# A change to a kernel

A Trainium2 kernel in Tile for eight cores. Each change is traced through the code before it is run; then its result is given, and at the end why.

## The inputs

From the reference program:

~~~python
kernel_name = 'mk_seq_preln_d1_jaxref_r8_a8c573'
_drawn_inputs = setup_float32
def setup_float32(seed: int=0):
    np.random.seed(seed)
    _w = jnp.asarray
    def _L0_attn_setup():
        import jax, jax.numpy as jnp
        import numpy as np
        B, T, E, H = (2, 256, 128, 16)
        D = E // H
        key = jax.random.key(0)
        k = jax.random.split(key, 6)
        return {'x': jax.random.normal(k[0], (B, T, E), dtype=jnp.float32), 'w_att_val': jax.random.normal(k[1], (H, D, D), dtype=jnp.float32) * (6.0 / D) ** 0.5, 'wv_w': jax.random.normal(k[2], (E, E), dtype=jnp.float32) * E ** (-0.5), 'wv_b': jnp.zeros((E,), dtype=jnp.float32), 'out_w': jax.random.normal(k[3], (E, E), dtype=jnp.float32) * E ** (-0.5), 'out_b': jnp.zeros((E,), dtype=jnp.float32)}
    _L0_attn_in = _L0_attn_setup()
    def _L0_ffn_setup():
        import jax, jax.numpy as jnp
        import numpy as np
        B, T, C, E, K, CAP, H = (8, 256, 128, 8, 2, 512, 512)
        key = jax.random.key(0)
        ks = jax.random.split(key, 6)
        s = 0.02
        return {'x': jax.random.normal(ks[0], (B, T, C), jnp.float32), 'rw1': s * jax.random.normal(ks[1], (C, H), jnp.float32), 'rb1': jnp.zeros((H,), jnp.float32), 'rw2': s * jax.random.normal(ks[2], (H, E), jnp.float32), 'rb2': jnp.zeros((E,), jnp.float32), 'ew1': s * jax.random.normal(ks[3], (E, C, H), jnp.float32), 'eb1': jnp.zeros((E, H), jnp.float32), 'ew2': s * jax.random.normal(ks[4], (E, H, C), jnp.float32), 'eb2': jnp.zeros((E, C), jnp.float32)}
    _L0_ffn_in = _L0_ffn_setup()
    _d = {'L0_attn_x': _L0_attn_in['x'], 'L0_attn_w_att_val': _L0_attn_in['w_att_val'], 'L0_attn_wv_w': _L0_attn_in['wv_w'], 'L0_attn_wv_b': _L0_attn_in['wv_b'], 'L0_attn_out_w': _L0_attn_in['out_w'], 'L0_attn_out_b': _L0_attn_in['out_b'], 'L0_ffn_rw1': _L0_ffn_in['rw1'], 'L0_ffn_rb1': _L0_ffn_in['rb1'], 'L0_ffn_rw2': _L0_ffn_in['rw2'], 'L0_ffn_rb2': _L0_ffn_in['rb2'], 'L0_ffn_ew1': _L0_ffn_in['ew1'], 'L0_ffn_eb1': _L0_ffn_in['eb1'], 'L0_ffn_ew2': _L0_ffn_in['ew2'], 'L0_ffn_eb2': _L0_ffn_in['eb2']}
    _x0 = _d['L0_attn_x']
    _d['L0_attn_x'] = jax.random.normal(jax.random.fold_in(jax.random.key(0), 1), (8, 512, 128), dtype=_x0.dtype)
    del _x0
    return _d
def setup_float32(seed=0):
    import zlib
    import numpy as np
    out = dict(_drawn_inputs(seed))
    spreads = {'L0_attn_wv_b': (0.0, 0.1),
     'L0_attn_out_b': (0.0, 0.1),
     'L0_ffn_rb1': (0.0, 0.1),
     'L0_ffn_rb2': (0.0, 0.1),
     'L0_ffn_eb1': (0.0, 0.757),
     'L0_ffn_eb2': (0.0, 0.1)}
    factors = {'L0_ffn_ew1': 2.693}
    for name, (base, spread) in spreads.items():
        noise = np.random.default_rng([zlib.crc32(name.encode()), seed]).standard_normal(out[name].shape)
        drawn = base * np.exp(spread * noise) if base else spread * noise
        out[name] = jnp.asarray(drawn.astype(out[name].dtype))
    for name, factor in factors.items():
        out[name] = (out[name] * factor).astype(out[name].dtype)
    return out
def setup_inputs():
    return {k: jnp.asarray(v).astype(jnp.bfloat16) for k, v in setup_float32(0).items()}
~~~

## The kernel

This version passes the check below.

~~~python
import numpy as np
import ml_dtypes
import concourse.bass as bass
import concourse.tile as tile
from concourse import mybir
from concourse.replica_groups import get_dma_mask_from_physical
from concourse.libnrt import CoreAddress, logical_to_physical_core_id
BF = mybir.dt.bfloat16
F32 = mybir.dt.float32
AF = mybir.ActivationFunctionType
OP = mybir.AluOpType
PSUM = bass.MemoryType.PSUM
def input_shard_spec():
    return {"L0_attn_x": (("core_a", "core_b", "hbm"), None, None)}
def kernel(tc, ins, outs):
    nc = tc.nc
    out = outs[0]
    x_d = ins["L0_attn_x"]
    NCH, NH, D, E, NE, HID = 4, 16, 8, 128, 8, 512
    cmat = np.zeros((128, 256), np.float32)
    cmat[:, 0:128] = np.eye(128)
    cmat[:, 128:256] = np.triu(np.ones((128, 128)), 1)
    cmat_d = nc.inline_tensor(cmat.astype(ml_dtypes.bfloat16), name="cmat")
    rk = np.zeros((8, 8, 128), np.float32)
    for p in range(8):
        rk[p, :p, :] = 1.0
    rk_d = nc.inline_tensor(rk, name="rankmask")
    SCALE = 1.0 / float(np.sqrt(8.0))
    groups = [list(range(8))]
    with (
        tc.tile_pool(name="const", bufs=1) as cp,
        tc.tile_pool(name="pp", bufs=8) as pp,
        tc.tile_pool(name="hp", bufs=4) as hp,
        tc.tile_pool(name="wk", bufs=2) as wk,
        tc.tile_pool(name="sc", bufs=5, space=PSUM) as scp,
        tc.tile_pool(name="zp", bufs=1, space=PSUM) as zp,
        tc.tile_pool(name="mp", bufs=1, space=PSUM) as mp,
        tc.tile_pool(name="op", bufs=1, space=PSUM) as op_,
    ):
        xt = cp.tile([128, NCH, E], BF, name="xt")
        cm = cp.tile([128, 256], BF, name="cm")
        wbd = cp.tile([128, 4, 128], BF, name="wbd")
        wvn = cp.tile([128, 128], BF, name="wvn")
        won = cp.tile([128, 128], BF, name="won")
        wvb = cp.tile([128, 1], BF, name="wvb")
        outb = cp.tile([1, 128], BF, name="outb")
        rb2b = cp.tile([128, NE], BF, name="rb2b")
        wraw = cp.tile([128, 9, HID], BF, name="wraw")
        wlast = cp.tile([128, 9, HID], BF, name="wlast")
        w1 = cp.tile([128, 9, HID], BF, name="w1")
        w2 = cp.tile([128, NE, 4, E], BF, name="w2")
        rw2 = cp.tile([128, 4, NE], BF, name="rw2")
        b2b = cp.tile([128, NE, E], BF, name="b2b")
        rmask = cp.tile([8, 128], F32, name="rmask")
        ident, tri = cm[:, 0:128], cm[:, 128:256]
        rw1_d, ew1_d = ins["L0_ffn_rw1"], ins["L0_ffn_ew1"]
        xpad = cp.tile([128, NCH, NH, 32], BF, name="xpad")
        nc.gpsimd.memset(wbd[:].bitcast(mybir.dt.uint32), 0)
        nc.gpsimd.memset(xpad[:].bitcast(mybir.dt.uint32), 0)
        nc.gpsimd.memset(xpad[:, :, :, 8:9], 1.0)
        nc.sync.dma_start(out=xt[:], in_=x_d.rearrange("b (p c) e -> p (b c) e", c=NCH))
        nc.scalar.dma_start(out=cm[:], in_=cmat_d[:])
        nc.scalar.dma_start(out=wvn[:], in_=ins["L0_attn_wv_w"][:, :])
        watt = ins["L0_attn_w_att_val"].rearrange("(g j) d e -> j d g e", j=4)
        for j in range(4):
            nc.sync.dma_start(out=wbd[32 * j:32 * j + 8, :, 32 * j:32 * j + 8], in_=watt[j])
        nc.sync.dma_start(out=won[:], in_=ins["L0_attn_out_w"][:, :])
        nc.sync.dma_start(out=wvb[:], in_=ins["L0_attn_wv_b"].rearrange("(p o) -> p o", o=1))
        nc.sync.dma_start(out=outb[:], in_=ins["L0_attn_out_b"].rearrange("(o e) -> o e", o=1))
        nc.sync.dma_start(out=wraw[:, 0, :], in_=rw1_d[:, :])
        nc.sync.dma_start(out=wlast[:, 0, :], in_=rw1_d[127:128, :].broadcast_to([128, HID]))
        nc.sync.dma_start(out=wraw[:, 1:9, :], in_=ew1_d.rearrange("e c h -> c e h"))
        nc.sync.dma_start(
            out=wlast[:, 1:9, :],
            in_=ew1_d[:, 127:128, :].rearrange("e c h -> c e h").broadcast_to([128, NE, HID]),
        )
        nc.sync.dma_start(out=rw2[:], in_=ins["L0_ffn_rw2"].rearrange("(j p) e -> p j e", p=128))
        nc.sync.dma_start(
            out=rb2b[:], in_=ins["L0_ffn_rb2"].rearrange("(o e) -> o e", o=1).broadcast_to([128, NE]))
        nc.sync.dma_start(out=w2[:], in_=ins["L0_ffn_ew2"].rearrange("e (j p) c -> p e j c", p=128))
        nc.sync.dma_start(
            out=b2b[:],
            in_=ins["L0_ffn_eb2"].rearrange("(o e) c -> o e c", o=1).broadcast_to([128, NE, E]),
        )
        pid = nc.sync.partition_id()
        nc.sync.dma_start(out=rmask[:], in_=rk_d[bass.ds(pid, 1)].rearrange("o r m -> (o r) m"))
        cnt_sb = cp.tile([1, 8], F32, name="cnt_sb")
        cnt_all = cp.tile([8, 8], F32, name="cnt_all")
        mine = [cp.tile([128, E], BF, name=f"mine{c}") for c in range(NCH)]
        fin = [cp.tile([128, 8, E], BF, name=f"fin{c}") for c in range(NCH)]
        dgs = [cp.tile([128, NE, 128], BF, name=f"dg{c}") for c in range(NCH)]
        ones_row = cp.tile([1, 128], BF, name="ones_row")
        ones_col = cp.tile([128, 1], BF, name="ones_col")
        eps = cp.tile([128, 1], F32, name="eps")
        vaug = cp.tile([128, NCH, NH, 9], BF, name="vaug")
        x2 = [cp.tile([128, 128], BF, name=f"x2_{i}") for i in range(2)]
        nc.vector.memset(eps[:], 1e-5)
        nc.vector.memset(ones_row[:], 1.0)
        nc.vector.memset(ones_col[:], 1.0)
        nc.gpsimd.memset(vaug[:, :, :, 8:9], 1.0)
        for i in range(2):
            nc.gpsimd.memset(x2[i][:, 127:128], 1.0)
        nc.scalar.preload_act_table_set("natural_log_exp_and_others")
        with tc.collective(replica_groups=groups, sems=5, shared_outs=[cnt_all[:]] + [f[:] for f in fin]) as cc, tc.manual_schedule():
            s_cnt, *s_fin = cc.sems
            st = wk.tile([128, NCH, 6], F32, name="st")
            mv = wk.tile([128, NCH, 2], F32, name="mv")
            for c in range(NCH):
                nc.vector.bn_stats(out=st[:, c, :], in_=xt[:, c, :])
            for c in range(NCH):
                nc.vector.bn_aggr(out=mv[:, c, :], in_=st[:, c, :])
            lnv = wk.tile([128, NCH], F32, name="lnv")
            rstd = wk.tile([128, NCH], F32, name="rstd")
            nc.scalar.activation(lnv[:], mv[:, :, 1], AF.Ln, bias=eps[:])
            nc.scalar.activation(rstd[:], lnv[:], AF.Exp, scale=-0.5)
            xn = cp.tile([128, NCH, E], BF, name="xn")
            for c in range(NCH):
                nc.vector.tensor_scalar(
                    out=xpad[:, c, :, 0:8], in0=xt[:, c, :].rearrange("p (h d) -> p h d", d=8),
                    scalar1=mv[:, c, 0:1], scalar2=rstd[:, c:c + 1], op0=OP.subtract, op1=OP.mult,
                )
            def norm_x(c):
                nc.vector.tensor_scalar(
                    out=xn[:, c, :], in0=xt[:, c, :], scalar1=mv[:, c, 0:1], scalar2=rstd[:, c:c + 1],
                    op0=OP.subtract, op1=OP.mult,
                )
            xg = cp.tile([128, 4, 512], BF, name="xg")
            xw = cp.tile([128, 4, 512], BF, name="xw")
            wvT = cp.tile([128, 128], BF, name="wvT")
            woT = cp.tile([128, 128], BF, name="woT")
            xT = cp.tile([128, 512], BF, name="xT")
            xres = cp.tile([128, NCH, E], F32, name="xres")
            cb = cp.tile([128, 128], F32, name="cb")
            x1 = cp.tile([128, NCH, E], F32, name="x1")
            x2T = cp.tile([128, NCH, 128], BF, name="x2T")
            yall = cp.tile([128, NCH, NE, E], BF, name="yall")
            mask = cp.tile([128, NCH, NE], BF, name="mask")
            gate = cp.tile([128, NCH, NE], F32, name="gate")
            ob = op_.tile([128, 512], F32, name="o")
            o_r = ob[:, 0:144].rearrange("p (h d) -> p h d", d=9)
            hop_a = ob[:, 144:208].bitcast(BF)
            hop_b = ob[:, 256:384]
            hop_c = ob[:, 384:392]
            def group_t(g, t):
                for c in range(NCH):
                    nc.tensor.transpose(t[:, 128 * c:128 * c + 128], xpad[:, c, 4 * g:4 * g + 4, :], ident)
                nc.vector.tensor_copy(out=xg[:, g, :], in_=t)
            def xw_chunk(c, g0, g1, pool, name, act):
                t = pool.tile([128, 4, 128], F32, name=name)
                for g in range(g0, g1):
                    nc.tensor.matmul(
                        t[:, g, :], lhsT=wbd[:, g, :], rhs=xg[:, g, 128 * c:128 * c + 128], start=True, stop=True)
                gs, cs = slice(g0, g1), slice(128 * c, 128 * c + 128)
                if act:
                    nc.scalar.activation(xw[:, gs, cs], t[:, gs, :], AF.Copy)
                else:
                    nc.vector.tensor_copy(out=xw[:, gs, cs], in_=t[:, gs, :])
            pss, pts = {}, {}
            def burst(p):
                c, g = divmod(p, 4)
                for j in range(4):
                    pss[4 * p + j] = scp.tile([128, 4, 128], F32, name="s")
                for js in ((0, 0), (1, 0), (2, 0), (0, 1), (1, 1), (2, 1), (0, 2), (1, 2), (2, 2), (3, 0),
                           (0, 3), (1, 3), (2, 3), (3, 1), (3, 2), (3, 3)):
                    j, s = js
                    nc.tensor.matmul(
                        pss[4 * p + j][:, s, :],
                        lhsT=xg[32 * j:32 * j + 32, g, 128 * s:128 * s + 128],
                        rhs=xw[32 * j:32 * j + 32, g, 128 * c:128 * c + 128],
                        start=True, stop=True,
                    )
            def expo(m):
                pt = pts[m] = pp.tile([128, 4, 128], BF, name="p")
                nc.scalar.activation(pt[:], pss.pop(m)[:], AF.Exp, scale=SCALE)
            def pv(m):
                h = m % 16
                pt = pts.pop(m)
                for s in range(4):
                    nc.tensor.matmul(
                        o_r[:, h, :], lhsT=pt[:, s, :], rhs=vaug[:, s, h, :], start=(s == 0), stop=(s == 3))
            def post(c):
                rz = wk.tile([128, NH, 1], F32, name="rz")
                nc.vector.reciprocal(out=rz[:], in_=o_r[:, :, 8:9])
                on = wk.tile([128, NH, 8], BF, name="on")
                nc.vector.tensor_tensor(out=on[:], in0=o_r[:, :, 0:8], in1=rz[:].broadcast_to([128, NH, 8]), op=OP.mult)
                yield
                nc.tensor.transpose(hop_a, on[:].rearrange("p h d -> p (h d)"), ident)
                oT = wk.tile([128, 128], BF, name="oT")
                nc.vector.tensor_copy(out=oT[:], in_=hop_a)
                yield
                nc.tensor.matmul(hop_b, lhsT=oT[:], rhs=woT[:], start=True, stop=True)
                nc.vector.tensor_tensor(out=x1[:, c, :], in0=hop_b, in1=xres[:, c, :], op=OP.add)
                st2 = wk.tile([128, 6], F32, name="st2")
                mv2 = wk.tile([128, 2], F32, name="mv2")
                nc.vector.bn_stats(out=st2[:], in_=x1[:, c, :])
                nc.vector.bn_aggr(out=mv2[:], in_=st2[:])
                yield
                l2 = wk.tile([128, 1], F32, name="l2")
                r2 = wk.tile([128, 1], F32, name="r2")
                nc.scalar.activation(l2[:], mv2[:, 1:2], AF.Ln, bias=eps[:])
                nc.scalar.activation(r2[:], l2[:], AF.Exp, scale=-0.5)
                xx = x2[c % 2]
                nc.vector.tensor_scalar(
                    out=xx[:, 0:127], in0=x1[:, c, 0:127], scalar1=mv2[:, 0:1], scalar2=r2[:],
                    op0=OP.subtract, op1=OP.mult,
                )
                yield
                nc.tensor.transpose(hop_a, xx[:], ident)
                nc.vector.tensor_copy(out=x2T[:, c, :], in_=hop_a)
                yield
                z = scp.tile([128, 4, 128], F32, name="s") if c == 3 else zp.tile([128, 4, 128], F32, name="z")
                for j in range(4):
                    nc.tensor.matmul(z[:, j, :], lhsT=w1[:, 0, 128 * j:128 * j + 128], rhs=x2T[:, c, :], start=True, stop=True)
                hr = wk.tile([128, 4, 128], BF, name="hr")
                nc.vector.tensor_scalar(out=hr[:], in0=z[:], scalar1=0.0, scalar2=None, op0=OP.max)
                yield
                for j in range(4):
                    nc.tensor.matmul(hop_c, lhsT=hr[:, j, :], rhs=rw2[:, j, :], start=(j == 0), stop=(j == 3))
                ls = wk.tile([128, 8], F32, name="ls")
                nc.vector.tensor_tensor(out=ls[:], in0=hop_c, in1=rb2b[:], op=OP.add)
                mx = wk.tile([128, 8], F32, name="mx")
                nc.vector.max(out=mx[:], in_=ls[:])
                nc.vector.tensor_scalar(out=mask[:, c, :], in0=ls[:], scalar1=mx[:, 1:2], scalar2=None, op0=OP.is_ge)
                df = wk.tile([128, 8], F32, name="df")
                nc.gpsimd.tensor_scalar(out=df[:], in0=ls[:], scalar1=mx[:, 0:1], scalar2=None, op0=OP.subtract)
                yield
                ex = wk.tile([128, 8], F32, name="ex")
                nc.scalar.activation(ex[:], df[:], AF.Exp)
                eg = wk.tile([128, 8], F32, name="eg")
                sm = wk.tile([128, 1], F32, name="sm")
                nc.vector.scalar_tensor_tensor(
                    out=eg[:], in0=ls[:], scalar=mx[:, 1:2], in1=ex[:], op0=OP.is_ge, op1=OP.mult, accum_out=sm[:],
                )
                rs = wk.tile([128, 1], F32, name="rs")
                nc.vector.reciprocal(out=rs[:], in_=sm[:])
                nc.gpsimd.tensor_scalar(out=gate[:, c, :], in0=eg[:], scalar1=rs[:], scalar2=None, op0=OP.mult)
            hhs, ys = {}, {}
            def l1(i, pool, name, act):
                c, e = divmod(i, 8)
                z = pool.tile([128, 4, 128], F32, name=name)
                for j in range(4):
                    nc.tensor.matmul(z[:, j, :], lhsT=w1[:, 1 + e, 128 * j:128 * j + 128], rhs=x2T[:, c, :], start=True, stop=True)
                hh = hhs[i] = hp.tile([128, 4, 128], BF, name="h")
                if act:
                    nc.scalar.activation(hh[:], z[:], AF.Relu)
                else:
                    nc.vector.tensor_scalar(out=hh[:], in0=z[:], scalar1=0.0, scalar2=None, op0=OP.max)
            def l2(i, pool, name):
                c, e = divmod(i, 8)
                if e % 4 == 0:
                    ys[c] = pool.tile([128, 4, E], F32, name=name)
                hh = hhs.pop(i)
                for j in range(4):
                    nc.tensor.matmul(ys[c][:, e % 4, :], lhsT=hh[:, j, :], rhs=w2[:, e, j, :], start=(j == 0), stop=(j == 3))
                if e % 4 == 3:
                    nc.vector.tensor_tensor(out=yall[:, c, e - 3:e + 1, :], in0=ys[c][:], in1=b2b[:, e - 3:e + 1, :], op=OP.add)
            norm_x(0)
            norm_x(1)
            group_t(0, scp.tile([128, 512], BF, name="s")[:])
            norm_x(2)
            norm_x(3)
            xw_chunk(0, 0, 1, scp, "s", True)
            group_t(1, mp.tile([128, 512], BF, name="m")[:])
            burst(0)
            expo(0)
            t = zp.tile([128, 256], BF, name="z")
            nc.tensor.transpose(t[:, 0:128], wvn[:], ident)
            nc.tensor.transpose(t[:, 128:256], won[:], ident)
            xw_chunk(0, 1, 2, mp, "m", False)
            nc.vector.tensor_copy(out=wvT[:], in_=t[:, 0:128])
            nc.vector.tensor_copy(out=woT[:], in_=t[:, 128:256])
            t = zp.tile([128, 512], BF, name="z")
            for c in range(NCH):
                nc.tensor.transpose(t[:, 128 * c:128 * c + 128], xn[:, c, :], ident)
            nc.vector.tensor_copy(out=xT[:], in_=t[:])
            group_t(2, mp.tile([128, 512], BF, name="m")[:])
            expo(1)
            burst(1)
            t = zp.tile([128, NCH, NH, 8], F32, name="z")
            for c in range(NCH):
                nc.tensor.matmul(t[:, c, :, :], lhsT=xT[:, 128 * c:128 * c + 128], rhs=wvT[:], start=True, stop=True)
            nc.vector.tensor_copy(out=vaug[:, :, :, 0:8], in_=t[:])
            group_t(3, ob[:, 0:256].bitcast(BF))
            xw_chunk(0, 2, 4, mp, "m", False)
            expo(2)
            expo(3)
            nc.gpsimd.tensor_tensor(out=w1[:, 0, :], in0=wraw[:, 0, :], in1=wlast[:, 0, :], op=OP.subtract)
            nc.sync.dma_start(out=w1[127:128, 0, :], in_=ins["L0_ffn_rb1"].rearrange("(o h) -> o h", o=1))
            for i in range(1, 9):
                nc.gpsimd.tensor_tensor(out=w1[:, i, :], in0=wraw[:, i, :], in1=wlast[:, i, :], op=OP.subtract)
            for c in range(NCH):
                nc.gpsimd.memset(fin[c][:].bitcast(mybir.dt.uint32), 0)
            nc.sync.dma_start(out=w1[127:128, 1:9, :], in_=ins["L0_ffn_eb1"].rearrange("(o e) h -> o e h", o=1))
            def setup_res():
                t = mp.tile([128, 128], F32, name="m")
                nc.tensor.matmul(t[:], lhsT=wvb[:].broadcast_to([128, 128]), rhs=woT[:], start=True, stop=False)
                nc.tensor.matmul(t[:], lhsT=ones_row[:], rhs=outb[:], start=False, stop=True)
                nc.vector.tensor_copy(out=cb[:], in_=t[:])
                for c in range(NCH):
                    nc.gpsimd.tensor_tensor(out=xres[:, c, :], in0=xt[:, c, :], in1=cb[:], op=OP.add)
            HOPS = (2, 3, 6, 8, 9, 12, 14)
            gens = {}
            n1 = n2 = 0
            def hops(m):
                for c in list(gens):
                    if m - 16 * (c + 1) in HOPS:
                        next(gens[c], None)
            for m in range(3, 64):
                j, p = m % 4, m // 4
                if j in (2, 3) and m - 16 * (m // 16) in (6, 14):
                    hops(m)
                if m + 1 < 64:
                    expo(m + 1)
                if j == 1 and p + 1 < 16:
                    burst(p + 1)
                if j == 0:
                    for i in range(0 if m == 4 else m - 2, m):
                        pv(i)
                if j == 2:
                    pv(m - 2)
                    pv(m - 1)
                if m >= 16 and m % 16 == 0:
                    gens[m // 16 - 1] = post(m // 16 - 1)
                    next(gens[m // 16 - 1])
                if m % 16 not in (6, 14):
                    hops(m)
                if m == 7:
                    setup_res()
                if m in (8, 11, 14):
                    xw_chunk((m - 8) // 3 + 1, 0, 4, zp, "z", False)
                if (p % 2 == 0 and j == 1) or (p % 2 == 1 and j in (0, 3)):
                    if n2 < n1:
                        l2(n2, mp, "m")
                        n2 += 1
                    if m >= 28 and m % 16 != 9 and 16 * (n1 // 8 + 1) + 12 <= m:
                        l1(n1, zp, "z", False)
                        n1 += 1
            pv(62)
            pv(63)
            gens[3] = post(3)
            next(gens[3])
            gen = gens[3]
            ybank = [0]
            def unit(act):
                nonlocal n1, n2
                if n1 < 32:
                    l1(n1, scp, "s", act)
                    n1 += 1
                while n2 < n1 - 2 or (n1 == 32 and n2 < 32):
                    if n2 % 4 == 0:
                        ybank[0] ^= 1
                    l2(n2, *((mp, "m") if ybank[0] else (zp, "z")))
                    n2 += 1
                    if n2 >= n1 - 1 and n1 < 32:
                        break
            for hop in range(7):
                next(gen, None)
                for _ in range(2 if hop in (0, 1, 2) else 1):
                    if n1 < 24:
                        unit(hop != 4)
            while n1 < 24:
                unit(True)
            for _ in gen:
                pass
            cps = ob[0:1, 400:408]
            for c in range(NCH):
                nc.tensor.matmul(cps, lhsT=ones_col[:], rhs=mask[:, c, :], start=(c == 0), stop=(c == 3))
            nc.vector.tensor_copy(out=cnt_sb[:], in_=cps)
            inc = cc.remote_dma_broadcast_einops(cnt_all[:], cnt_sb[:], remote_sem=s_cnt, repeat="R p c -> S (R p) c")
            cc.wait_inc(s_cnt, inc, acquire=[cnt_all[:]])
            while n1 < 32:
                unit(n1 % 2 == 0)
            po = ob[:, 0:32].rearrange("p (c e) -> p c e", e=8)
            for cq in range(NCH):
                nc.tensor.matmul(
                    po, lhsT=tri, rhs=mask[:, cq:cq + 1, :].broadcast_to([128, NCH, NE]), start=(cq == 0), stop=False,
                )
            for cq in range(NCH):
                for c in range(cq + 1, NCH):
                    nc.tensor.matmul(po[:, c, :], lhsT=ident, rhs=mask[:, cq, :], start=False, stop=False)
            for c in range(NCH):
                nc.tensor.matmul(po[:, c, :], lhsT=rmask[:], rhs=cnt_all[:], start=False, stop=(c == 3))
            gk = wk.tile([128, NCH, NE], F32, name="gk")
            nc.vector.scalar_tensor_tensor(out=gk[:], in0=po, scalar=512.0, in1=gate[:], op0=OP.is_lt, op1=OP.mult)
            for c in range(NCH):
                dg = dgs[c]
                for e in range(NE):
                    if e < 5:
                        nc.vector.tensor_scalar(out=dg[:, e, :], in0=ident, scalar1=gk[:, c, e:e + 1], scalar2=None, op0=OP.mult)
                    else:
                        nc.scalar.activation(dg[:, e, :], ident, AF.Copy, scale=gk[:, c, e:e + 1])
                ps = scp.tile([128, E], F32, name="s")
                for e in range(NE):
                    nc.tensor.matmul(ps[:], lhsT=dg[:, e, :], rhs=yall[:, c, e, :], start=(e == 0), stop=(e == NE - 1))
                nc.vector.tensor_tensor(out=mine[c][:], in0=ps[:], in1=x1[:, c, :], op=OP.add)
            for arm in tc.SwitchCoreId([mybir.EngineType.Pool], n=128):
                r = arm.logical % 8
                if r == 0:
                    total = 0
                    for q in range(1, 8):
                        sender = logical_to_physical_core_id(arm.logical + q, 0)
                        total += bin(get_dma_mask_from_physical(sender, arm.pa.phys)).count("1")
                    for c in range(NCH):
                        cc.wait_inc(s_fin[c], total, acquire=[fin[c][:]])
                else:
                    tp = logical_to_physical_core_id(arm.logical - r, 0)
                    tgt = CoreAddress.from_physical(tp)
                    for c in range(NCH):
                        cc.remote_dma(
                            fin[c][:, r, :], mine[c][:], remote_sem=s_fin[c],
                            pid=tgt.pnc, routing_id=tgt.rid,
                            dma_engine_mask=get_dma_mask_from_physical(arm.pa.phys, tp),
                        )
            ov = out.rearrange("b (p c) e -> p b c e", c=NCH)
            for c in range(NCH):
                nc.scalar.dma_start(out=ov[:, 0, c, :], in_=mine[c][:])
            for c in range(NCH):
                nc.sync.dma_start(out=ov[:, 1:8, c, :], in_=fin[c][:, 1:8, :])
~~~

## The check

Each version is built for the chip and then run in the instruction-level simulator with its race detector on. The run must end, and the outputs must be finite and agree with the reference within bounds. A version can fail by a data race, a semaphore race, a deadlock, NaN or inf, wrong values, a read of memory that it has not written, or a refusal by the build. The simulator fills memory that was never written with NaN and refuses most reads of bytes that still belong to an earlier tile. Tile gives a tile its slot at its first write; tiles of one tag take their slots in the order in which the code first writes them, while other ready work may be reordered; a deadlock over slots is found when the kernel is built. The race detector takes semaphore waits and drains, with what follows from them, as order. Queue order serves between TensorE's matmuls and transposes, except in the row-tile case below; on another engine it does not order a compute instruction's write after an earlier compute instruction's read, whatever the distance. It also counts as data races, when nothing orders them, two engines on one PSUM bank and 32-partition quadrant, reads included; two matmuls from different row tiles of one tiling mode into one bank and quadrant; and two Pool instructions in which different Q7 cores both read or both write the same 16 partitions, the cores being counted from each operand's start partition. A wait on an engine's compute instruction covers its earlier compute instructions. Most reads of SBUF or PSUM bytes last written under another tensor's name are refused, padding included.

## Change 1, to the kernel above

~~~diff
--- before.py
+++ after.py
@@ -94,6 +94,8 @@
         eps = cp.tile([128, 1], F32, name="eps")
         vaug = cp.tile([128, NCH, NH, 9], BF, name="vaug")
         x2 = [cp.tile([128, 128], BF, name=f"x2_{i}") for i in range(2)]
+        wz = cp.tile([128, 512], BF, name="wz")
+        nc.vector.memset(wz[:], 0.0)
         nc.vector.memset(eps[:], 1e-5)
         nc.vector.memset(ones_row[:], 1.0)
         nc.vector.memset(ones_col[:], 1.0)
@@ -141,6 +143,10 @@
             hop_a = ob[:, 144:208].bitcast(BF)
             hop_b = ob[:, 256:384]
             hop_c = ob[:, 384:392]
+            def warm(n):
+                t = zp.tile([128, 512], F32, name="z")
+                for _ in range(n):
+                    nc.tensor.matmul(t[:], lhsT=wz[:, 0:128], rhs=wz[:], start=True, stop=True)
             def group_t(g, t):
                 for c in range(NCH):
                     nc.tensor.transpose(t[:, 128 * c:128 * c + 128], xpad[:, c, 4 * g:4 * g + 4, :], ident)
@@ -208,11 +214,22 @@
                 nc.tensor.transpose(hop_a, xx[:], ident)
                 nc.vector.tensor_copy(out=x2T[:, c, :], in_=hop_a)
                 yield
-                z = scp.tile([128, 4, 128], F32, name="s") if c == 3 else zp.tile([128, 4, 128], F32, name="z")
-                for j in range(4):
-                    nc.tensor.matmul(z[:, j, :], lhsT=w1[:, 0, 128 * j:128 * j + 128], rhs=x2T[:, c, :], start=True, stop=True)
                 hr = wk.tile([128, 4, 128], BF, name="hr")
-                nc.vector.tensor_scalar(out=hr[:], in0=z[:], scalar1=0.0, scalar2=None, op0=OP.max)
+                if c < 3:
+                    z = zp.tile([128, 4, 128], F32, name="z")
+                    for j in range(4):
+                        nc.tensor.matmul(z[:, j, :], lhsT=w1[:, 0, 128 * j:128 * j + 128], rhs=x2T[:, c, :], start=True, stop=True)
+                    nc.vector.tensor_scalar(out=hr[:], in0=z[:], scalar1=0.0, scalar2=None, op0=OP.max)
+                else:
+                    for q in range(2):
+                        z = scp.tile([128, 2, 128], F32, name="s")
+                        for j in range(2):
+                            jj = 2 * q + j
+                            nc.tensor.matmul(z[:, j, :], lhsT=w1[:, 0, 128 * jj:128 * jj + 128], rhs=x2T[:, c, :], start=True, stop=True)
+                        if q == 0:
+                            nc.vector.tensor_scalar(out=hr[:, 0:2, :], in0=z[:], scalar1=0.0, scalar2=None, op0=OP.max)
+                        else:
+                            nc.scalar.activation(hr[:, 2:4, :], z[:], AF.Relu)
                 yield
                 for j in range(4):
                     nc.tensor.matmul(hop_c, lhsT=hr[:, j, :], rhs=rw2[:, j, :], start=(j == 0), stop=(j == 3))
@@ -235,16 +252,19 @@
                 nc.vector.reciprocal(out=rs[:], in_=sm[:])
                 nc.gpsimd.tensor_scalar(out=gate[:, c, :], in0=eg[:], scalar1=rs[:], scalar2=None, op0=OP.mult)
             hhs, ys = {}, {}
-            def l1(i, pool, name, act):
+            zs = {}
+            yq = []
+            def l1(i, pool, name):
                 c, e = divmod(i, 8)
-                z = pool.tile([128, 4, 128], F32, name=name)
+                z = zs[i] = pool.tile([128, 4, 128], F32, name=name)
                 for j in range(4):
                     nc.tensor.matmul(z[:, j, :], lhsT=w1[:, 1 + e, 128 * j:128 * j + 128], rhs=x2T[:, c, :], start=True, stop=True)
+            def relu(i, act):
                 hh = hhs[i] = hp.tile([128, 4, 128], BF, name="h")
                 if act:
-                    nc.scalar.activation(hh[:], z[:], AF.Relu)
+                    nc.scalar.activation(hh[:], zs.pop(i)[:], AF.Relu)
                 else:
-                    nc.vector.tensor_scalar(out=hh[:], in0=z[:], scalar1=0.0, scalar2=None, op0=OP.max)
+                    nc.vector.tensor_scalar(out=hh[:], in0=zs.pop(i)[:], scalar1=0.0, scalar2=None, op0=OP.max)
             def l2(i, pool, name):
                 c, e = divmod(i, 8)
                 if e % 4 == 0:
@@ -253,123 +273,143 @@
                 for j in range(4):
                     nc.tensor.matmul(ys[c][:, e % 4, :], lhsT=hh[:, j, :], rhs=w2[:, e, j, :], start=(j == 0), stop=(j == 3))
                 if e % 4 == 3:
-                    nc.vector.tensor_tensor(out=yall[:, c, e - 3:e + 1, :], in0=ys[c][:], in1=b2b[:, e - 3:e + 1, :], op=OP.add)
+                    yq.append((c, e, ys[c]))
+            def yevac():
+                while yq:
+                    c, e, y = yq.pop(0)
+                    nc.vector.tensor_tensor(out=yall[:, c, e - 3:e + 1, :], in0=y[:], in1=b2b[:, e - 3:e + 1, :], op=OP.add)
+            warm(8)
+            twv = ob[:, 0:128].bitcast(BF)
+            nc.tensor.transpose(twv[:, 0:128], wvn[:], ident)
+            nc.tensor.transpose(twv[:, 128:256], won[:], ident)
+            nc.vector.tensor_copy(out=wvT[:], in_=twv[:, 0:128])
+            nc.vector.tensor_copy(out=woT[:], in_=twv[:, 128:256])
+            group_t(0, scp.tile([128, 512], BF, name="s")[:])
             norm_x(0)
-            norm_x(1)
-            group_t(0, scp.tile([128, 512], BF, name="s")[:])
-            norm_x(2)
-            norm_x(3)
             xw_chunk(0, 0, 1, scp, "s", True)
             group_t(1, mp.tile([128, 512], BF, name="m")[:])
             burst(0)
             expo(0)
-            t = zp.tile([128, 256], BF, name="z")
-            nc.tensor.transpose(t[:, 0:128], wvn[:], ident)
-            nc.tensor.transpose(t[:, 128:256], won[:], ident)
             xw_chunk(0, 1, 2, mp, "m", False)
-            nc.vector.tensor_copy(out=wvT[:], in_=t[:, 0:128])
-            nc.vector.tensor_copy(out=woT[:], in_=t[:, 128:256])
+            expo(1)
+            group_t(2, mp.tile([128, 512], BF, name="m")[:])
+            group_t(3, ob[:, 128:384].bitcast(BF))
+            norm_x(1)
+            norm_x(2)
+            norm_x(3)
+            burst(1)
+            xw_chunk(0, 2, 4, mp, "m", False)
             t = zp.tile([128, 512], BF, name="z")
             for c in range(NCH):
                 nc.tensor.transpose(t[:, 128 * c:128 * c + 128], xn[:, c, :], ident)
             nc.vector.tensor_copy(out=xT[:], in_=t[:])
-            group_t(2, mp.tile([128, 512], BF, name="m")[:])
-            expo(1)
-            burst(1)
-            t = zp.tile([128, NCH, NH, 8], F32, name="z")
+            expo(2)
+            t = mp.tile([128, NCH, NH, 8], F32, name="m")
             for c in range(NCH):
                 nc.tensor.matmul(t[:, c, :, :], lhsT=xT[:, 128 * c:128 * c + 128], rhs=wvT[:], start=True, stop=True)
             nc.vector.tensor_copy(out=vaug[:, :, :, 0:8], in_=t[:])
-            group_t(3, ob[:, 0:256].bitcast(BF))
-            xw_chunk(0, 2, 4, mp, "m", False)
-            expo(2)
             expo(3)
-            nc.gpsimd.tensor_tensor(out=w1[:, 0, :], in0=wraw[:, 0, :], in1=wlast[:, 0, :], op=OP.subtract)
+            def fold(i0, i1):
+                for i in range(i0, i1):
+                    nc.gpsimd.tensor_tensor(out=w1[:, i, :], in0=wraw[:, i, :], in1=wlast[:, i, :], op=OP.subtract)
+            fold(0, 1)
             nc.sync.dma_start(out=w1[127:128, 0, :], in_=ins["L0_ffn_rb1"].rearrange("(o h) -> o h", o=1))
-            for i in range(1, 9):
-                nc.gpsimd.tensor_tensor(out=w1[:, i, :], in0=wraw[:, i, :], in1=wlast[:, i, :], op=OP.subtract)
-            for c in range(NCH):
-                nc.gpsimd.memset(fin[c][:].bitcast(mybir.dt.uint32), 0)
-            nc.sync.dma_start(out=w1[127:128, 1:9, :], in_=ins["L0_ffn_eb1"].rearrange("(o e) h -> o e h", o=1))
             def setup_res():
                 t = mp.tile([128, 128], F32, name="m")
                 nc.tensor.matmul(t[:], lhsT=wvb[:].broadcast_to([128, 128]), rhs=woT[:], start=True, stop=False)
                 nc.tensor.matmul(t[:], lhsT=ones_row[:], rhs=outb[:], start=False, stop=True)
                 nc.vector.tensor_copy(out=cb[:], in_=t[:])
+                nc.gpsimd.tensor_tensor(out=xres[:, 0, :], in0=xt[:, 0, :], in1=cb[:], op=OP.add)
+                fold(1, 4)
+                nc.gpsimd.tensor_tensor(out=xres[:, 1, :], in0=xt[:, 1, :], in1=cb[:], op=OP.add)
+                fold(4, 9)
+                nc.sync.dma_start(out=w1[127:128, 1:9, :], in_=ins["L0_ffn_eb1"].rearrange("(o e) h -> o e h", o=1))
+                for c in (2, 3):
+                    nc.gpsimd.tensor_tensor(out=xres[:, c, :], in0=xt[:, c, :], in1=cb[:], op=OP.add)
                 for c in range(NCH):
-                    nc.gpsimd.tensor_tensor(out=xres[:, c, :], in0=xt[:, c, :], in1=cb[:], op=OP.add)
-            HOPS = (2, 3, 6, 8, 9, 12, 14)
+                    nc.gpsimd.memset(fin[c][:].bitcast(mybir.dt.uint32), 0)
+            HOPS = (2, 4, 7, 10, 12, 15, 18)
             gens = {}
             n1 = n2 = 0
-            def hops(m):
+            due = {}
+            def hops(m, only):
                 for c in list(gens):
-                    if m - 16 * (c + 1) in HOPS:
+                    d = m - 16 * (c + 1)
+                    if d in HOPS and (d in (7, 18)) == only:
                         next(gens[c], None)
             for m in range(3, 64):
                 j, p = m % 4, m // 4
-                if j in (2, 3) and m - 16 * (m // 16) in (6, 14):
-                    hops(m)
+                hops(m, True)
                 if m + 1 < 64:
                     expo(m + 1)
                 if j == 1 and p + 1 < 16:
                     burst(p + 1)
-                if j == 0:
-                    for i in range(0 if m == 4 else m - 2, m):
+                if m in (6, 8):
+                    for i in range(0 if m == 6 else 4, 4 if m == 6 else 8):
                         pv(i)
-                if j == 2:
+                elif m > 8 and j in (0, 2):
                     pv(m - 2)
                     pv(m - 1)
                 if m >= 16 and m % 16 == 0:
                     gens[m // 16 - 1] = post(m // 16 - 1)
                     next(gens[m // 16 - 1])
-                if m % 16 not in (6, 14):
-                    hops(m)
+                hops(m, False)
+                for i in due.pop(m, ()):
+                    relu(i, False)
+                yevac()
                 if m == 7:
                     setup_res()
                 if m in (8, 11, 14):
                     xw_chunk((m - 8) // 3 + 1, 0, 4, zp, "z", False)
+                if m < 28 and j in (0, 2) or m in (7, 9):
+                    warm(1)
                 if (p % 2 == 0 and j == 1) or (p % 2 == 1 and j in (0, 3)):
-                    if n2 < n1:
+                    if n2 < n1 and n2 in hhs:
                         l2(n2, mp, "m")
                         n2 += 1
-                    if m >= 28 and m % 16 != 9 and 16 * (n1 // 8 + 1) + 12 <= m:
-                        l1(n1, zp, "z", False)
+                    if m % 16 != 12 and 16 * (n1 // 8 + 1) + 15 <= m:
+                        l1(n1, zp, "z")
+                        due.setdefault(min(63, m + (2 if j == 1 else 1)), []).append(n1)
                         n1 += 1
+            for i in due.pop(63, ()):
+                relu(i, False)
+            gen = post(3)
             pv(62)
             pv(63)
-            gens[3] = post(3)
-            next(gens[3])
-            gen = gens[3]
-            ybank = [0]
-            def unit(act):
-                nonlocal n1, n2
-                if n1 < 32:
-                    l1(n1, scp, "s", act)
-                    n1 += 1
-                while n2 < n1 - 2 or (n1 == 32 and n2 < 32):
-                    if n2 % 4 == 0:
-                        ybank[0] ^= 1
-                    l2(n2, *((mp, "m") if ybank[0] else (zp, "z")))
-                    n2 += 1
-                    if n2 >= n1 - 1 and n1 < 32:
-                        break
-            for hop in range(7):
-                next(gen, None)
-                for _ in range(2 if hop in (0, 1, 2) else 1):
+            next(gen)
+            ybank = 0
+            def start_unit(act):
+                nonlocal n1
+                l1(n1, scp, "s")
+                relu(n1, act)
+                n1 += 1
+            def end_unit():
+                nonlocal n2, ybank
+                if n2 % 4 == 0:
+                    ybank ^= 1
+                l2(n2, *((zp, "z") if ybank else (mp, "m")))
+                n2 += 1
+            for _ in gens[2]:
+                pass
+            start_unit(True)
+            while n2 < n1 - 1:
+                end_unit()
+            for n, flush in ((1, False), (3, True), (1, False), (1, False), (1, True), (0, False)):
+                next(gen)
+                for i in range(n):
                     if n1 < 24:
-                        unit(hop != 4)
-            while n1 < 24:
-                unit(True)
+                        start_unit(True)
+                        if i == 0 and flush:
+                            yevac()
+                        end_unit()
+            cps = ob[0:1, 400:408]
+            for c in range(NCH):
+                nc.tensor.matmul(cps, lhsT=ones_col[:], rhs=mask[:, c, :], start=(c == 0), stop=(c == 3))
+            nc.vector.tensor_copy(out=cnt_sb[:], in_=cps)
             for _ in gen:
                 pass
-            cps = ob[0:1, 400:408]
-            for c in range(NCH):
-                nc.tensor.matmul(cps, lhsT=ones_col[:], rhs=mask[:, c, :], start=(c == 0), stop=(c == 3))
-            nc.vector.tensor_copy(out=cnt_sb[:], in_=cps)
             inc = cc.remote_dma_broadcast_einops(cnt_all[:], cnt_sb[:], remote_sem=s_cnt, repeat="R p c -> S (R p) c")
             cc.wait_inc(s_cnt, inc, acquire=[cnt_all[:]])
-            while n1 < 32:
-                unit(n1 % 2 == 0)
             po = ob[:, 0:32].rearrange("p (c e) -> p c e", e=8)
             for cq in range(NCH):
                 nc.tensor.matmul(
@@ -378,21 +418,30 @@
             for cq in range(NCH):
                 for c in range(cq + 1, NCH):
                     nc.tensor.matmul(po[:, c, :], lhsT=ident, rhs=mask[:, cq, :], start=False, stop=False)
-            for c in range(NCH):
-                nc.tensor.matmul(po[:, c, :], lhsT=rmask[:], rhs=cnt_all[:], start=False, stop=(c == 3))
+            while n2 < 32:
+                if n1 < 32:
+                    start_unit(n1 % 2 == 0)
+                if n1 - n2 > 2 or n1 == 32:
+                    end_unit()
+                    yevac()
+            nc.tensor.matmul(
+                po, lhsT=rmask[:], rhs=cnt_all[:].unsqueeze(1).broadcast_to([8, NCH, NE]), start=False, stop=True)
             gk = wk.tile([128, NCH, NE], F32, name="gk")
             nc.vector.scalar_tensor_tensor(out=gk[:], in0=po, scalar=512.0, in1=gate[:], op0=OP.is_lt, op1=OP.mult)
-            for c in range(NCH):
-                dg = dgs[c]
-                for e in range(NE):
-                    if e < 5:
-                        nc.vector.tensor_scalar(out=dg[:, e, :], in0=ident, scalar1=gk[:, c, e:e + 1], scalar2=None, op0=OP.mult)
-                    else:
-                        nc.scalar.activation(dg[:, e, :], ident, AF.Copy, scale=gk[:, c, e:e + 1])
-                ps = scp.tile([128, E], F32, name="s")
-                for e in range(NE):
-                    nc.tensor.matmul(ps[:], lhsT=dg[:, e, :], rhs=yall[:, c, e, :], start=(e == 0), stop=(e == NE - 1))
-                nc.vector.tensor_tensor(out=mine[c][:], in0=ps[:], in1=x1[:, c, :], op=OP.add)
+            pfs = {}
+            for c in range(NCH + 1):
+                if c < NCH:
+                    dg = dgs[c]
+                    for e in range(NE):
+                        if e % 8 in (2, 5, 7):
+                            nc.scalar.activation(dg[:, e, :], ident, AF.Copy, scale=gk[:, c, e:e + 1])
+                        else:
+                            nc.vector.tensor_scalar(out=dg[:, e, :], in0=ident, scalar1=gk[:, c, e:e + 1], scalar2=None, op0=OP.mult)
+                    ps = pfs[c] = scp.tile([128, E], F32, name="s")
+                    for e in range(NE):
+                        nc.tensor.matmul(ps[:], lhsT=dg[:, e, :], rhs=yall[:, c, e, :], start=(e == 0), stop=(e == NE - 1))
+                if c:
+                    nc.vector.tensor_tensor(out=mine[c - 1][:], in0=pfs[c - 1][:], in1=x1[:, c - 1, :], op=OP.add)
             for arm in tc.SwitchCoreId([mybir.EngineType.Pool], n=128):
                 r = arm.logical % 8
                 if r == 0:
~~~

### Trace

1. Hunks in diff order.
 - `wz` [128,512] bf16: new, 1 KiB per partition, zeroed by VectorE.
 - `warm(n)`: matmuls into a `zp` tile "z" that nothing reads.
 - `post` segment 5: for c == 3, two half tiles from `scp`, one evacuated on VectorE, one on ScalarE.
 - `l1` split into `l1` and `relu` (dict `zs`); `l2` queues its evacuation in `yq`, drained by `yevac`.
 - Preamble: wv/wo transposes go to `ob[:, 0:128]`, `group_t(3)` to `ob[:, 128:384]`, the vaug product to `mp`; norms move.
 - `fold(1, 4)` and `fold(4, 9)`, the eb1 DMA and the `fin` memsets move into `setup_res`.
 - `HOPS` and the main loop are re-timed, with `due` and `warm(1)`.
 - Tail: `start_unit`/`end_unit`; `cps` moves before the last `post` segment; the rmask matmul becomes one broadcast matmul; the final combine is skewed by one chunk.

2. `wz` and `warm`. Does any byte go unwritten? `nc.vector.memset(wz[:], 0.0)` covers all 512 columns, and both operands of the matmul are slices of it. The output is 512 fp32, one 2 KiB bank. Repeated `start=True` writes come from TensorE alone with K=128, so queue order serves. The tile is released after its last matmul, so the next "z" tile can take the slot.

3. Preamble PSUM. `twv` is 128 fp32 columns seen as 256 bf16, filled by two 128-column transposes and read in full by two copies. `ob[:, 128:384]` is 256 fp32, or 512 bf16, as `group_t` needs. Both are views of `ob`, so no foreign name is read, and Tile serializes different engines on that bank. In `mp` the order is group_t(1), xw_chunk(0,1,2), group_t(2), xw_chunk(0,2,4), vaug; each is copied out before the next is first written.

 Does a value get read too early? `wvT` is copied before the vaug product. All four `norm_x` calls precede the xn transposes. `group_t(0)` reads `xpad`, written in the earlier loop. burst(1) uses g=1, whose `xw` came from xw_chunk(0,1,2). burst(2), at m=5, uses g=2, written by xw_chunk(0,2,4).

4. `scp` slots, five. Tiles: 1 group_t(0), 2 xw_chunk, 3-6 burst(0), 7-10 burst(1). Tile 10 needs tile 5, freed by expo(2), which stands after burst(1). Can this form a cycle? TensorE stalls at the tenth matmul of burst(1). ScalarE reaches expo(2) after xw_chunk's copy, expo(0) and expo(1), none of which needs anything later on TensorE; expo(2) needs only burst(0). So it runs and frees the slot. At m=5, burst(2) needs expo(3) to expo(6), all already written; later trips keep that distance.

5. `pp`, eight slots. Before pv(0) at m=6 the calls expo(0) to expo(7) have been made, exactly eight tiles. expo(8), at m=7, follows pv(0..3). At m=8, expo(9) comes and then pv(4..7). From m=10 pairs m-2, m-1 go: 8,9 at 10; 14,15 at 16, before `post(0)` begins; 60,61 at 62; then 62,63 after the loop. Every head is covered once.

6. `post` timing. There are eight segments: one at d=0, then seven at 2, 4, 7, 10, 12, 15, 18. c=0 runs at 16, 18, 20, 23, 26, 28, 31, 34. c=2 starts at 48 and reaches segment 6 at 63; `for _ in gens[2]` runs its segment 7. At m=34 the `only` split runs c=0's last segment and c=1's first hop once each. `wk` has two buffers per tag and at most two chunks overlap. Accumulation groups in `ob` (pv, hop_b, hop_c) are each issued back to back, so no `first_mm` cuts an open group.

7. `zp` with the deferred relu. l1 points are m mod 8 = 1, 4, 7, with relu due at 3, 5, 8. The first is m=31 (16+15): l1(0), relu at 32. m=33: l2(0), l1(1), relu 35. 36: l1(2), relu 37. 39: l1(3), relu 40. 41: l2(3), l1(4), relu 43. At m=44 the router of c=1 takes "z": relu(4) is already written, and `m % 16 != 12` bars an l1. 47: l1(5). 49: l1(6). 52: l1(7). 55: l1(8). 57: l1(9), relu 59. 60: router only. 63: l1(10) is appended under key 63 after that key was popped; the second `due.pop(63, ())` catches it. `warm` stops at m=26 and xw_chunk at 14, before any l1. x2T of chunk 0 is written at m=26, before 31.

8. `mp` with deferred evacuation. l2(3) at 41 fills a tile; `yevac` at 42; l2(4) at 44 opens the next. l2(7) at 55; `yevac` at 56; l2(8) at 57. l2(9) at 60. So each evacuation is written before the slot is wanted.

9. Tail by hand, with n1=11, n2=10. l1(11); l2(10) continues the open `mp` tile, n2=11. Hop 1: l1(12), l2(11), queued. Hop 2: l1(13), flush, l2(12) toggles to `zp`, free since relu(10); l1(14), l2(13), l1(15), l2(14). Hop 3: l1(16), l2(15), queued. Hop 4: l1(17), l2(16) toggles to `mp`, freed by the flush of hop 2. Hop 5: l1(18), flush, l2(17). Hop 6: segment 6 only. The last loop starts with n1=19, n2=18 and holds at most three live "h" tiles out of four; `yevac` follows each l2, so l2(20), l2(24) and l2(28) find their banks free. l1(24..31) read x2T of chunk 3, written in segment 4. All 32 units reach `yall`.

10. Router halves for c=3: jj runs 0,1 then 2,3; `hr[:, 0:2]` and `hr[:, 2:4]` cover `hr`; the two `scp` tiles are separate banks, so VectorE and ScalarE do not meet.

11. Counts and `po`. mask of chunk 3 is written in segment 6, before `cps`. Segment 7 touches no PSUM. `po` opens with `start=True`; between it and the rmask matmul only `scp`, `mp` and `zp` banks are written, so its bits survive. rhs is [8,4,8] with step 0 in the middle, matching `po` [128,4,8]; the sum is the same as four slices, and the mask matmul already takes a broadcast rhs.

12. `fin` memsets now follow the `xres` adds on Pool. Could a peer's write reach core 0's `fin` before its memset, since the VectorE wait on `xres` no longer covers it? Pool's `df` of chunk 0 comes after the memsets; ScalarE's `ex` waits for `df`, VectorE's `eg` waits for `ex`, and `cnt_sb` follows on VectorE, its counts resting on later masks. The broadcast reads `cnt_sb`, and peers send `fin` only after `cc.wait_inc(s_cnt, ...)` and work using those counts. The chain closes the order. fold(1..8) then the eb1 DMA precede the first expert read at m=31, and `xres` precedes x1 at m=20.

13. The combine: four `ps` tiles in five slots; chunk c-1 is added after chunk c's matmuls, and the fifth trip finishes chunk 3. `mine` is complete before the sends.

14. No fault was found. The riskiest change is the `fin` memset move, closed by the `df`, `ex`, `eg` chain; next is the deferred relu on the single "z" slot, closed by `due` and the second `due.pop(63, ())`. The forecast is a pass.

Verdict before the run: it passes the check (chance of passing: 86 in 100).

### Result

The version passed the check.

## Why change 1 passed

A near version read memory that it had not written, or went out of bounds:

~~~text
concourse.bass_interp.WorkerFailure: Worker process crashed during simulation: 1 (exit code 1), 2 (exit code 1), 3 (exit code 1), 4 (exit code 1), 5 (exit code 1), 7 (exit code 1), 8 (exit code 1)
Worker 1 raised RuntimeError: Attempt to read data for sbuf tensor gate_222 (id: 59) accessed memory that's partially uninitialized
(The other workers' errors are in this exception's `raised`, and on stderr.)
~~~

From that version to this one:

~~~diff
--- before.py
+++ after.py
@@ -390,4 +390,6 @@
                 l2(n2, *((zp, "z") if ybank else (mp, "m")))
                 n2 += 1
+            for _ in gens[2]:
+                pass
             start_unit(True)
             while n2 < n1 - 1:
~~~

What the near version leaves out is the last segment of `post(2)`, the only code that writes `gate[:, 2, :]`. `post` has seven yields, so eight segments. Chunk 2 starts at m=48 with the first; `HOPS = (2, 4, 7, 10, 12, 15, 18)` places the others at 50, 52, 55, 58, 60, 63 and 66. The main loop, `range(3, 64)`, ends at 63, so the segment at 66, which ends in the write of `gate`, is left over. In the kernel before the change the last hop was 14, thus m=62, inside the loop.

This version runs it with `for _ in gens[2]:`. The near version differs only by lacking that loop and its `pass`, and it stopped with "sbuf tensor gate_222 ... accessed memory that's partially uninitialized". The message does not name the reader, but the only instruction in the code that reads `gate` is the one that writes `gk`, with `in1=gate[:]`: chunks 0, 1 and 3 were written and chunk 2 was not, which fits "partially". Chunk 3 is drained by `for _ in gen:`. The rule, that a read of unwritten bytes is refused, comes from the check and the message; the segment count comes from the code.

On a chip. No chip run of this version is shown, and a pass in the simulator leaves that open.

The trace in hindsight. The forecast was right. Step 6 decided it: it counted eight segments, put chunk 2's segment 6 (counted from 0) at m=63 and credited `for _ in gens[2]` with segment 7. Recounted and holding: the unit counts n1=11, n2=10 after the loop, the tenth matmul of burst(1), the l1 and relu points, and the bank toggles at l2(12) and l2(16). Step 14 ranked the `fin` memset move and the deferred relu as riskiest and left out the drain of chunk 2, though step 6 had covered it. The pass fits the `df`, `ex`, `eg` order of step 12 and the build's acceptance of the slot orders in steps 4, 5, 7 and 8. No step rested on left-out lines.

To carry over. When a change re-times the segments of a generator inside a fixed loop, add the last start to the last offset and compare with the loop's end; any segment left over must be drained before its output is read.
